# A change to a kernel

A Trainium2 kernel in raw Bass. Each change is traced through the code before it is run; then its result is given, and at the end why.

## The kernel

This version passes the check below. Lines that stand in the diff are not repeated here, as marked.

~~~python
from contextlib import ExitStack
import concourse.bass as bass
from concourse import mybir
F32 = mybir.dt.float32
F32R = mybir.dt.float32r
I32 = mybir.dt.int32
ALU = mybir.AluOpType
ACT = mybir.ActivationFunctionType
AX = mybir.AxisListType
ENG = mybir.EngineType
def cond_resid_kernel(nc, x, idx, w0, Wg, Wu, Wd, A_in, B_all, A_down, out):
    S, C, D = x.shape
    N, R2, BW = B_all.shape
    R = R2 // 2
    I = Wg.shape[1]
    P = 128
    SG = P // C
    G = S // SG
    K = D // P
    CH = 512
    NC = I // CH
    T = CH // P
    KK = NC * T
# ... lines 24 to 29 stand in the diff
            return ctx.enter_context(nc.sbuf_tensor(name, shape, dt))
        def sem(name):
            return ctx.enter_context(nc.semaphore(name))
        def bank(name):
            return ctx.enter_context(nc.psum_tensor(name, [P, 512], F32))
        idx_i = sb("idx_i", [P, S], I32)
        idx_f = sb("idx_f", [P, G, SG])
        own = sb("own", [P, 2 * SG])
        idx_own = sb("idx_own", [P, G])
        n_row = sb("n_row", [P, N])
        act_warm = sb("act_warm", [P, 1])
        onehot = sb("onehot", [P, G, N])
        idx_sel = sb("idx_sel", [P, G, SG])
        ident = sb("ident", [P, P])
# ... lines 44 to 49 stand in the diff
        xT = sb("xT", [P, G, 4, P])
        xs_hi = sb("xs_hi", [P, 2, 4, P], F32R)
        xs_lo = sb("xs_lo", [P, 2, 4, P], F32R)
        a_raw = sb("a_raw", [P, 2, N, K, R])
        a_grp = sb("a_grp", [P, 2, K, 2, SG, R])
        xa = sb("xa", [P, 2, 2, SG, 2, R])
        w_raw = sb("w_raw", [P, NC, 2, K, CH])
        w_hi = sb("w_hi", [P, 2, K, I], F32R)
        w_lo = sb("w_lo", [P, 2, K, I], F32R)
        row = sb("row", [P, 1], I32)
        row_bit = sb("row_bit", [P, 1], I32)
        is_lo = sb("is_lo", [P, 1])
        sign_lo = sb("sign_lo", [P, 1])
        b_raw = sb("b_raw", [P, 2, 2 * I])
        bd_raw = sb("bd_raw", [P, 2, D])
# ... lines 65 to 71 stand in the diff
        h = sb("h", [P, 2, T, P])
        hT_hi = sb("hT_hi", [P, 2, T, P], F32R)
        hT_lo = sb("hT_lo", [P, 2, T, P], F32R)
        xd = sb("xd", [P, SG, 2, R])
        xd_hi = sb("xd_hi", [P, P], F32R)
        xd_lo = sb("xd_lo", [P, P], F32R)
        out_sb = sb("out_sb", [P, 2, D])
        gate_ps = [bank(f"gate_ps{i}") for i in range(2)]
        up_ps = [bank(f"up_ps{i}") for i in range(2)]
        y_ps = [bank(f"y_ps{i}") for i in range(2)]
        hT_ps = bank("hT_ps")
        side_ps = bank("side_ps")
        def l0_at(g):
            return (gate_ps[g] if g < 2 else side_ps)[:, 0:D]
        def x1T_at(g):
            return (up_ps[g] if g < 2 else side_ps)[:, D:D + K * P]
        def a_at(g):
            return (y_ps[g] if g < 2 else side_ps)[:, 0:2 * LR]
        def xaT_at(g):
            return (hT_ps, side_ps)[min(g, 1)][:, D:D + 2 * P]
        idx_in = sem("idx_in")
        w0_in = sem("w0_in")
        x_in = [sem(f"x_in{i}") for i in range(G // 2)]
        a_in = sem("a_in")
        wg_in = [sem(f"wg_in{c}") for c in range(NC)]
        wu_in = [sem(f"wu_in{c}") for c in range(NC)]
        ad_in = sem("ad_in")
# ... lines 99 to 108 stand in the diff
        consts_ready = sem("consts_ready")
        out_sent = [sem(f"out_sent{i}") for i in range(2)]
        dve_step = sem("dve_step")
# ... lines 112 to 118 stand in the diff
        x1_ready = sem("x1_ready")
        x1T_done = sem("x1T_done")
        x1T_ready = sem("x1T_ready")
        a_grp_ready = sem("a_grp_ready")
        a_done = sem("a_done")
        xa_ready = sem("xa_ready")
        xaT_done = sem("xaT_done")
        xaT_ready = sem("xaT_ready")
        split_hi = sem("split_hi")
# ... lines 128 to 134 stand in the diff
        h_ready = sem("h_ready")
        hT_done = sem("hT_done")
        hT_hi_ready = sem("hT_hi_ready")
        hT_lo_ready = sem("hT_lo_ready")
        down_done = sem("down_done")
        xd_ready = sem("xd_ready")
        xdT_done = sem("xdT_done")
        xd_hi_ready = sem("xd_hi_ready")
        xd_lo_ready = sem("xd_lo_ready")
        y_done = sem("y_done")
        out_ready = sem("out_ready")
# ... lines 146 to 164 stand in the diff
            return slice(LR, LR + D) if g % 2 == 0 else slice(0, D)
        tok = x.rearrange("(g s) c d -> (s c) g d", g=G)
        out_tok = out.rearrange("(g s) c d -> g (s c) d", g=G)
        block = ctx.enter_context(nc.Block())
        def load_x(eng, i):
            eng.dma_start(x_sb[:, 2 * i:2 * i + 2], tok[:, 2 * i:2 * i + 2]).then_inc(x_in[i], 16)
        def load_w(eng, c):
            for m, (W, arrived) in enumerate(((Wg, wg_in), (Wu, wu_in))):
                eng.dma_start(w_raw[:, c, m], W.rearrange("(p k) i -> p k i", k=K)[:, :, c * CH:(c + 1) * CH]
                              ).then_inc(arrived[c], 16)
# ... lines 175 to 181 stand in the diff
                _, ns = nc.values_load_multi_w_load_instructions(
# ... lines 183 to 199 stand in the diff
                    rows = B_all[bass.ds(ns[s], 1), :, 2 * I:BW].rearrange("a r i -> (a r) i")
                    sp.dma_start(bd_raw[s * C:(s + 1) * C, g % 2], rows).then_inc(bd_raw_in[g % 2], 16)
            def store(g):
                sp.wait_ge(out_ready, g + 1)
                sp.dma_start(out_tok[g], out_sb[:, g % 2]).then_inc(out_sent[g % 2], 16)
            gather_b(0)
            gather_b(1)
            for i in range(2, G // 2):
                load_x(sp, i)
            for g in range(G):
                if g + 2 < G:
                    gather_b(g + 2)
                if g >= 2:
                    store(g - 2)
            store(G - 2)
            store(G - 1)
            for b in range(2):
                sp.wait_ge(out_sent[b], 16 * (G // 2))
        @block.gpsimd
        def _(pool):
            pool.memset(ident[:], 0.0).then_inc(ident_step, 1)
# ... lines 221 to 227 stand in the diff
            def adapters(g):
                _, ns = nc.values_load_multi_w_load_instructions(
                    idx_i[0:1, SG * g:SG * (g + 1)], engines=[ENG.Pool], min_val=0, max_val=N - 1,
                    skip_runtime_bounds_check_because="adapter indices are 0..N-1")
                return ns
            def gather_a(g):
                ns = adapters(g)
                if g >= 2:
                    pool.wait_ge(a_done, g - 1)
                for s in range(SG):
                    last = pool.tensor_copy(
                        a_grp[:, g % 2, :, :, s, :],
                        a_raw[:, :, bass.ds(ns[s], 1), :, :].rearrange("p m a k r -> p k (m a) r"))
# ... lines 241 to 256 stand in the diff
            gather_a(2)
            for g in range(G):
                gather_ad(g)
                if g + 3 < G:
# ... lines 261 to 279 stand in the diff
                               ACT.Copy).then_inc(x1T_ready, 1)
            def xaT_out(g):
                act.wait_ge(xaT_done, g + 1)
                act.activation(xT[:, g, K:K + 2], xaT_at(g).rearrange("p (m t) -> p m t", m=2),
                               ACT.Copy).then_inc(xaT_ready, 1)
            def weight_hi(i):
# ... lines 286 to 324 stand in the diff
                    act.wait_ge(h_ready, q - 1)
                act.activation(sg[:, q % 2], gate_ps[q % 2][:], ACT.Silu).then_inc(silu_ready, 1)
            def hidden_hi(q):
                act.wait_ge(hT_done, q + 1)
                if q >= 2:
                    act.wait_ge(down_done, q - 1)
                act.activation(hT_hi[:, q % 2], hT_ps[:].rearrange("p (t n) -> p t n", t=T),
                               ACT.Copy).then_inc(hT_hi_ready, 1)
            def rank_hi(g):
                act.wait_ge(xdT_done, g + 1)
                if g + 3 < G:
                    act.wait_ge(xaT_done, g + 4)
                if g >= 1:
                    act.wait_ge(y_done, g)
                act.activation(xd_hi[:], side_ps[:, 0:P], ACT.Copy).then_inc(xd_hi_ready, 1)
            for q in range(Q + 1):
                g, c = q // NC, q % NC
                if q < Q:
                    silu(q)
                if q >= 1:
                    hidden_hi(q - 1)
                if c == 0 and g + 1 < G:
                    group_hi(g + 1)
                if c == 1 and g >= 1:
# ... lines 349 to 372 stand in the diff
                if g >= 4:
                    pe.wait_ge(xd_lo_ready, g - 3)
                pe.matmul(l0_at(g), w0_diag[:, g].rearrange("p s c -> p (s c)"), x_sb[:, g],
                          start=True, stop=True).then_inc(l0_done, 1)
            def x1_turn(g):
                if g == 0:
                    pe.wait_ge(ident_ready, 1)
                pe.wait_ge(x1_ready, g + 1)
                for k in range(K):
                    mm = pe.transpose(x1T_at(g)[:, k * P:(k + 1) * P], x1[:, g, k], ident[:])
                mm.then_inc(x1T_done, 1)
            def rank_in(g):
                pe.wait_ge(x1T_ready, g + 1)
                pe.wait_ge(a_grp_ready, g + 1)
                for k in range(K):
                    mm = pe.matmul(a_at(g), xT[:, g, k],
                                   a_grp[:, g % 2, k].rearrange("p m s r -> p (m s r)"),
                                   start=(k == 0), stop=(k == K - 1))
                mm.then_inc(a_done, 1)
            def xa_turn(g):
                pe.wait_ge(xa_ready, g + 1)
                for m in range(2):
# ... lines 395 to 419 stand in the diff
                g, c = q // NC, q % NC
                if c == 0:
                    pe.wait_ge(xs_hi_ready, g + 1)
# ... lines 423 to 433 stand in the diff
                    pe.wait_ge(xaT_ready, 1)
                else:
                    pe.wait_ge(hT_hi_ready, q)
                    pe.wait_ge(hT_lo_ready, q)
                for t in range(T):
                    mm = pe.transpose(hT_ps[:, t * P:(t + 1) * P], h[:, q % 2, t], ident[:])
                mm.then_inc(hT_done, 1)
# ... lines 441 to 447 stand in the diff
                    pe.wait_ge(split_hi, WD_SPLIT[c])
                    pe.wait_ge(split_lo, WD_SPLIT[c])
                pe.wait_ge(hT_hi_ready, q + 1)
                pe.wait_ge(hT_lo_ready, q + 1)
                at = 0 if g % 2 == 0 else LR
                ps = y_ps[g % 2][:, 0:LR + D]
                for t in range(T):
                    kk = c * T + t
                    hi, lo = (wdx[:, l, kk, at:at + LR + D] for l in range(2))
                    pe.matmul(ps, hT_hi[:, q % 2, t], hi, start=(kk == 0), stop=False)
                    pe.matmul(ps, hT_hi[:, q % 2, t], lo, start=False, stop=False)
                    mm = pe.matmul(ps, hT_lo[:, q % 2, t], hi, start=False, stop=(kk == KK - 1))
                mm.then_inc(down_done, 1)
            def rank_turn(g):
                pe.wait_ge(xd_ready, g + 1)
                if g >= 1:
                    pe.wait_ge(xd_lo_ready, g)
                if g + 3 < G:
                    pe.wait_ge(xa_ready, g + 4)
                pe.transpose(side_ps[:, 0:P], xd[:].rearrange("p s l r -> p (s l r)"), ident[:]).then_inc(xdT_done, 1)
            def rank_out(g):
                pe.wait_ge(bd_grp_ready, g + 1)
                pe.wait_ge(xd_hi_ready, g + 1)
                pe.wait_ge(xd_lo_ready, g + 1)
                ps = y_ps[g % 2][:, out_cols(g)]
# ... lines 473 to 479 stand in the diff
                    gate(q)
                if q >= 1:
                    hidden_turn(q - 1)
                if c == 0 and n < G:
                    l0(n)
                if c == 1 and g >= 1:
                    rank_turn(g - 1)
                if c == 1 and n < G:
                    xa_turn(n)
                if q < Q:
                    up(q)
                if c == 0 and n < G:
                    x1_turn(n)
                if c == 1 and g >= 1:
                    rank_out(g - 1)
                if q >= 1:
                    down(q - 1)
                if c == 0 and n < G:
                    rank_in(n)
            rank_turn(G - 1)
            rank_out(G - 1)
        @block.vector
        def _(dve):
            steps = 0
            def chain(ins):
                nonlocal steps
# ... lines 506 to 511 stand in the diff
            chain(dve.memset(own[:], 0.0))
# ... lines 513 to 518 stand in the diff
            chain(dve.tensor_tensor(idx_sel[:], idx_f[:], own_g, ALU.mult))
# ... lines 520 to 539 stand in the diff
                                  ALU.add).then_inc(x1_ready, 1)
            def xa_place(g):
                dve.wait_ge(a_done, g + 1)
                if g >= 2:
                    dve.wait_ge(xaT_done, g - 1)
                dve.tensor_tensor(
                    xa[:, g % 2].rearrange("p m s l r -> p (m s) l r"),
                    a_at(g).rearrange("p (j r) -> p j r", r=R).unsqueeze(2)
                    .to_broadcast([P, 2 * SG, 2, R]),
                    own[:].unsqueeze(2).unsqueeze(3).to_broadcast([P, 2 * SG, 2, R]), ALU.mult).then_inc(xa_ready, 1)
            def weight_lo(i):
# ... lines 551 to 584 stand in the diff
                                  hT_hi[:, q % 2].bitcast(F32), ALU.subtract).then_inc(hT_lo_ready, 1)
            def hidden(q):
                dve.wait_ge(silu_ready, q + 1)
                dve.wait_ge(up_done, q + 1)
                if q >= 2:
                    dve.wait_ge(hT_done, q - 1)
                dve.tensor_tensor(h[:, q % 2], up_ps[q % 2][:].rearrange("n (p t) -> n t p", t=T),
                                  sg[:, q % 2].rearrange("n (p t) -> n t p", t=T), ALU.mult).then_inc(h_ready, 1)
            def rank_place(g):
                dve.wait_ge(down_done, NC * (g + 1))
                if g >= 1:
                    dve.wait_ge(xdT_done, g)
                dve.tensor_tensor(
                    xd[:], y_ps[g % 2][:, rank_cols(g)].rearrange("p (s r) -> p s r", s=SG).unsqueeze(2)
                    .to_broadcast([P, SG, 2, R]),
                    own[:, 0:SG].unsqueeze(2).unsqueeze(3).to_broadcast([P, SG, 2, R]), ALU.mult).then_inc(xd_ready, 1)
            def rank_lo(g):
                dve.wait_ge(xd_hi_ready, g + 1)
                if g + 3 < G:
                    dve.wait_ge(xaT_ready, g + 4)
                dve.tensor_tensor(xd_lo[:], side_ps[:, 0:P], xd_hi[:].bitcast(F32), ALU.subtract).then_inc(xd_lo_ready, 1)
            def final(g):
                dve.wait_ge(y_done, g + 1)
                if g >= 2:
                    dve.wait_ge(out_sent[g % 2], 16 * (g // 2))
                dve.tensor_tensor(by_tile(out_sb[:, g % 2]), by_tile(y_ps[g % 2][:, out_cols(g)]), x1[:, g],
                                  ALU.add).then_inc(out_ready, 1)
            for q in range(Q + 1):
                g, c = q // NC, q % NC
                n = g + 2
                if c == 1 and g >= 1:
                    rank_place(g - 1)
                if c == 0 and n < G:
                    x1_add(n)
                if q >= 1:
                    hidden_lo(q - 1)
                if c == 1 and g >= 1:
# ... lines 622 to 640 stand in the diff
            rank_place(G - 1)
            rank_lo(G - 1)
            final(G - 1)
def kernel(x, itok_B_0_7, L0_cond_weights, L1_cond_Wg, L1_cond_Wu, L1_cond_Wd, L1_cond_Ag, L1_cond_Bg,
           L1_cond_Au, L1_cond_Bu, L1_cond_Ad, L1_cond_Bd):
    import numpy as _np
    import concourse.bacc as _bacc
    from concourse import mybir as _mybir
    from concourse.bass_utils import run_bass_kernel_spmd as _run
    P, T = 128, 4
    N, D, R = L1_cond_Ag.shape
    I = L1_cond_Ad.shape[1]
    a_in = _np.stack([L1_cond_Ag, L1_cond_Au]).reshape(2, N, P, D // P, R).transpose(2, 0, 1, 3, 4)
    a_down = _np.reshape(L1_cond_Ad, (N, I // (P * T), P, T, R)).transpose(2, 0, 1, 3, 4).reshape(P, N, I // P, R)
    w0 = _np.transpose(L0_cond_weights, (1, 2, 0))
    C = w0.shape[0]
    b_all = _np.concatenate([L1_cond_Bg, L1_cond_Bu, L1_cond_Bd], axis=2)
    data = {
        "x": x, "idx": itok_B_0_7, "w0": _np.concatenate([w0] * (P // C)),
        "Wg": L1_cond_Wg, "Wu": L1_cond_Wu, "Wd": L1_cond_Wd, "A_in": a_in,
        "B_all": _np.concatenate([b_all, b_all], axis=1), "A_down": a_down,
    }
    nc = _bacc.Bacc("TRN2", target_bir_lowering=False, num_devices=1)
    arrays, args = {}, []
    for name, a in data.items():
        a = _np.ascontiguousarray(a)
        arrays[f"in_{name}"] = a
        args.append(nc.dram_tensor(f"in_{name}", a.shape, _mybir.dt.from_np(a.dtype), kind="ExternalInput").ap())
    args.append(nc.dram_tensor("out_dram", x.shape, _mybir.dt.float32, kind="ExternalOutput").ap())
    cond_resid_kernel(nc, *args)
    r = _run(nc, [arrays], core_ids=[0])
    return r.results[0]["out_dram"]
~~~

## The check

Each version is built for the chip and then run in the instruction-level simulator with its race detector on. The run must end, and the outputs must be finite and agree with the reference within bounds. A version can fail by a data race, a semaphore race, a deadlock, NaN or inf, wrong values, a read of memory that it has not written, or a refusal by the build. The simulator fills memory that was never written with NaN and refuses most reads of bytes that still belong to an earlier tile.

## Change 1, to the kernel above

~~~diff
--- before.py
+++ after.py
@@ -24,6 +24,7 @@
     Q = G * NC
     LR = SG * R
     WX = 2 * LR + D
+    WARM = 14
     assert 2 * LR == P and SG * C == P and 2 * R == C and BW == 2 * I + D
     with ExitStack() as ctx:
         def sb(name, shape, dt=F32):
@@ -44,6 +45,7 @@
         w0_rep = sb("w0_rep", [P, C, N])
         w0_prod = sb("w0_prod", [P, 2, C, N])
         w0_own = sb("w0_own", [P, G, C])
+        pe_warm = sb("pe_warm", [P, P])
         w0_diag = sb("w0_diag", [P, G, SG, C])
         x_sb = sb("x_sb", [P, G, D])
         x1 = sb("x1", [P, G, K, P])
@@ -65,7 +67,7 @@
         b_grp = sb("b_grp", [P, 2, 2 * I], F32R)
         bd_grp = sb("bd_grp", [P, 2, D], F32R)
         ad_raw = sb("ad_raw", [P, N, KK, R])
-        ad_hl = sb("ad_hl", [P, N, 2, KK, R], F32R)
+        ad_grp = sb("ad_grp", [P, 2, KK, SG, R])
         wd_raw = sb("wd_raw", [P, NC, T, D])
         wdx = sb("wdx", [P, 2, KK, WX], F32R)
         sg = sb("sg", [P, 2, CH])
@@ -99,10 +101,8 @@
         wd_in = [sem(f"wd_in{c}") for c in range(NC)]
         b_raw_in = [sem(f"b_raw_in{i}") for i in range(2)]
         bd_raw_in = [sem(f"bd_raw_in{i}") for i in range(2)]
-        b_gate_hi_ready = sem("b_gate_hi_ready")
-        b_gate_ready = sem("b_gate_ready")
-        b_up_hi_ready = sem("b_up_hi_ready")
-        b_up_ready = sem("b_up_ready")
+        b_hi_ready = sem("b_hi_ready")
+        b_ready = sem("b_ready")
         bd_hi_ready = sem("bd_hi_ready")
         bd_grp_ready = sem("bd_grp_ready")
         row_ready = sem("row_ready")
@@ -112,7 +112,7 @@
         ident_step = sem("ident_step")
         ident_ready = sem("ident_ready")
         n_row_ready = sem("n_row_ready")
-        diag_zeroed = sem("diag_zeroed")
+        warm_ready = sem("warm_ready")
         w0_own_ready = sem("w0_own_ready")
         diag_ready = sem("diag_ready")
         l0_done = sem("l0_done")
@@ -128,7 +128,11 @@
         split_lo = sem("split_lo")
         xs_hi_ready = sem("xs_hi_ready")
         xs_lo_ready = sem("xs_lo_ready")
+        x1_hi_ready = sem("x1_hi_ready")
+        x1_lo_ready = sem("x1_lo_ready")
         ad_grp_ready = sem("ad_grp_ready")
+        ad_hi_ready = sem("ad_hi_ready")
+        ad_lo_ready = sem("ad_lo_ready")
         gate_done = sem("gate_done")
         up_done = sem("up_done")
         silu_ready = sem("silu_ready")
@@ -146,19 +150,23 @@
         def w_chunk(mat, c, arrived):
             cols = slice(c * CH, (c + 1) * CH)
             return (w_raw[:, c, mat], w_hi[:, mat, :, cols], w_lo[:, mat, :, cols], (arrived, 16))
+        def b_part(tile, c):
+            return tile.rearrange("p (m i) -> p m i", m=2)[:, :, c * CH:(c + 1) * CH]
         WD = slice(LR, LR + D)
+        OWN = [(0, 1), (1, 2), (2, 4), (4, 6), (6, 8)]
         splits = [
             w_chunk(0, 0, wg_in[0]),
             w_chunk(1, 0, wu_in[0]),
-            (ad_raw[:], ad_hl[:, :, 0], ad_hl[:, :, 1], (ad_in, 16)),
             w_chunk(0, 1, wg_in[1]),
             w_chunk(1, 1, wu_in[1]),
             (wd_raw[:, 0], wdx[:, 0, 0:T, WD], wdx[:, 1, 0:T, WD], (wd_in[0], 16)),
             (wd_raw[:, 1], wdx[:, 0, T:KK, WD], wdx[:, 1, T:KK, WD], (wd_in[1], 16)),
         ]
-        W_SPLIT, AD_SPLIT, WD_SPLIT = {(0, 0): 1, (1, 0): 2, (0, 1): 4, (1, 1): 5}, 3, (6, 7)
+        W_SPLIT, WD_SPLIT = {(0, 0): 1, (1, 0): 2, (0, 1): 3, (1, 1): 4}, (5, 6)
         def by_tile(ap):
             return ap.rearrange("q (p k) -> q k p", k=K)
+        def ad_cols(g):
+            return slice(0, LR) if g % 2 == 0 else slice(LR + D, WX)
         def rank_cols(g):
             return slice(0, LR) if g % 2 == 0 else slice(D, D + LR)
         def out_cols(g):
@@ -175,7 +183,7 @@
         @block.sync
         def _(sp):
             sp.dma_start(idx_i[:], idx.partition_broadcast(P)).then_inc(idx_in, 16)
-            sp.dma_start(w0_rep[:], w0).then_inc(w0_in, 16)
+            load_x(sp, 0)
             load_w(sp, 0)
             sp.wait_ge(idx_in, 16)
             def gather_b(g):
@@ -183,17 +191,17 @@
                     idx_i[0:1, SG * g:SG * (g + 1)], engines=[ENG.SP], min_val=0, max_val=N - 1,
                     skip_runtime_bounds_check_because="adapter indices are 0..N-1")
                 if g >= 2:
-                    sp.wait_ge(b_up_ready, g - 1)
+                    sp.wait_ge(b_ready, NC * (g - 1))
                 for s in range(SG):
                     rows = B_all[bass.ds(ns[s], 1), :, 0:2 * I].rearrange("a r i -> (a r) i")
                     sp.dma_start(b_raw[s * C:(s + 1) * C, g % 2], rows).then_inc(b_raw_in[g % 2], 16)
                 if g == 0:
-                    sp.dma_start(ad_raw[:], A_down).then_inc(ad_in, 16)
                     load_x(sp, 1)
                     load_w(sp, 1)
-                    for c in range(NC):
-                        sp.dma_start(wd_raw[:, c].rearrange("p t d -> p (t d)"),
-                                     Wd.rearrange("(c p t) d -> c p (t d)", c=NC, t=T)[c]).then_inc(wd_in[c], 16)
+                    sp.dma_start(ad_raw[:], A_down).then_inc(ad_in, 16)
+                if g < NC:
+                    sp.dma_start(wd_raw[:, g].rearrange("p t d -> p (t d)"),
+                                 Wd.rearrange("(c p t) d -> c p (t d)", c=NC, t=T)[g]).then_inc(wd_in[g], 16)
                 if g >= 2:
                     sp.wait_ge(bd_grp_ready, g - 1)
                 for s in range(SG):
@@ -221,7 +229,6 @@
             pool.wait_ge(ident_step, 1)
             pool.affine_select(out=ident[:], in_=ident[:], compare_op=ALU.not_equal, fill=1.0, base=0,
                                pattern=[[-1, P]], channel_multiplier=1).then_inc(ident_ready, 1)
-            pool.memset(w0_diag[:], 0.0).then_inc(diag_zeroed, 1)
             pool.iota(row[:], pattern=[[0, 1]], base=0, channel_multiplier=1).then_inc(row_ready, 1)
             pool.wait_ge(idx_in, 16)
             pool.wait_ge(a_in, 16)
@@ -241,16 +248,14 @@
                 last.then_inc(a_grp_ready, 1)
             def gather_ad(g):
                 ns = adapters(g)
-                at = 0 if g % 2 == 0 else LR + D
                 if g == 0:
-                    pool.wait_ge(split_hi, AD_SPLIT)
-                    pool.wait_ge(split_lo, AD_SPLIT)
-                if g >= 2:
-                    pool.wait_ge(down_done, NC * (g - 1))
+                    pool.wait_ge(ad_in, 16)
+                if g >= 2:
+                    pool.wait_ge(ad_lo_ready, g - 1)
                 for s in range(SG):
                     last = pool.tensor_copy(
-                        wdx[:, :, :, at + s * R:at + (s + 1) * R].rearrange("p l t r -> p (l t) r"),
-                        ad_hl[:, bass.ds(ns[s], 1)].rearrange("p a l t r -> p (a l t) r"))
+                        ad_grp[:, g % 2, :, s, :],
+                        ad_raw[:, bass.ds(ns[s], 1)].rearrange("p a t r -> p (a t) r"))
                 last.then_inc(ad_grp_ready, 1)
             gather_a(0)
             gather_a(1)
@@ -261,19 +266,10 @@
                     gather_a(g + 3)
         @block.scalar
         def _(act):
-            load_x(act, 0)
+            act.dma_start(w0_rep[:], w0).then_inc(w0_in, 16)
             act.dma_start(a_raw[:], A_in).then_inc(a_in, 16)
             act.wait_ge(n_row_ready, 1)
             act.activation(act_warm[:], n_row[:, 0:1], ACT.Silu)
-            def diagonal(i):
-                if i == 0:
-                    act.wait_ge(diag_zeroed, 1)
-                act.wait_ge(w0_own_ready, i + 1)
-                gs = slice(2 * i, 2 * i + 2)
-                for s in range(SG):
-                    rows = slice(s * C, (s + 1) * C)
-                    last = act.activation(w0_diag[rows, gs, s, :], w0_own[rows, gs, :], ACT.Copy)
-                last.then_inc(diag_ready, 1)
             def x1T_out(g):
                 act.wait_ge(x1T_done, g + 1)
                 act.activation(xT[:, g, 0:K], x1T_at(g).rearrange("p (k t) -> p k t", k=K),
@@ -286,39 +282,47 @@
                 raw, hi, _, (arrived, count) = splits[i]
                 act.wait_ge(arrived, count)
                 act.activation(hi, raw, ACT.Copy).then_inc(split_hi, 1)
+            def x1_hi_first():
+                act.wait_ge(x1T_ready, 1)
+                act.activation(xs_hi[:, 0, 0:K], xT[:, 0, 0:K], ACT.Copy).then_inc(x1_hi_ready, 1)
             def group_hi(g):
                 act.wait_ge(x1T_ready, g + 1)
                 act.wait_ge(xaT_ready, g + 1)
                 if g >= 2:
                     act.wait_ge(up_done, NC * (g - 1))
-                act.activation(xs_hi[:, g % 2], xT[:, g], ACT.Copy).then_inc(xs_hi_ready, 1)
-            def b_hi(g, mat):
+                k = slice(K, K + 2) if g == 0 else slice(0, K + 2)
+                act.activation(xs_hi[:, g % 2, k], xT[:, g, k], ACT.Copy).then_inc(xs_hi_ready, 1)
+            def b_hi(g, c):
                 act.wait_ge(b_raw_in[g % 2], 16 * SG * (g // 2 + 1))
                 if g == 0:
                     act.wait_ge(consts_ready, 2)
                 if g >= 2:
-                    act.wait_ge((gate_done, up_done)[mat], NC * (g - 1))
-                cols = slice(mat * I, (mat + 1) * I)
-                act.activation(b_grp[:, g % 2, cols], b_raw[:, g % 2, cols], ACT.Copy, scale=sign_lo[:]
-                               ).then_inc((b_gate_hi_ready, b_up_hi_ready)[mat], 1)
+                    act.wait_ge(up_done, NC * (g - 2) + c + 1)
+                act.activation(b_part(b_grp[:, g % 2], c), b_part(b_raw[:, g % 2], c), ACT.Copy, scale=sign_lo[:]
+                               ).then_inc(b_hi_ready, 1)
+            def ad_hi(g):
+                act.wait_ge(ad_grp_ready, g + 1)
+                if g >= 2:
+                    act.wait_ge(down_done, NC * (g - 1))
+                act.activation(wdx[:, 0, :, ad_cols(g)], ad_grp[:, g % 2].rearrange("p t s r -> p t (s r)"),
+                               ACT.Copy).then_inc(ad_hi_ready, 1)
             def bd_hi(g):
                 act.wait_ge(bd_raw_in[g % 2], 16 * SG * (g // 2 + 1))
                 if g >= 2:
                     act.wait_ge(y_done, g - 1)
                 act.activation(bd_grp[:, g % 2], bd_raw[:, g % 2], ACT.Copy, scale=sign_lo[:]).then_inc(bd_hi_ready, 1)
-            diagonal(0)
+            x1T_out(0)
+            x1_hi_first()
             weight_hi(0)
-            x1T_out(0)
             x1T_out(1)
-            diagonal(1)
+            xaT_out(0)
+            group_hi(0)
             weight_hi(1)
-            xaT_out(0)
             xaT_out(1)
-            group_hi(0)
-            for mat in range(2):
-                b_hi(0, mat)
-            for i in (2, 3, 4):
-                weight_hi(i)
+            b_hi(0, 0)
+            weight_hi(2)
+            weight_hi(3)
+            b_hi(0, 1)
             def silu(q):
                 act.wait_ge(gate_done, q + 1)
                 if q >= 2:
@@ -349,24 +353,28 @@
                     rank_hi(g - 1)
                 if c == 1 and g + 2 < G:
                     xaT_out(g + 2)
+                if q == 0:
+                    ad_hi(0)
                 if q in (0, 1):
-                    weight_hi(5 + q)
+                    weight_hi(4 + q)
                 if q == 1:
                     bd_hi(0)
                 if q < Q and g + 1 < G:
                     b_hi(g + 1, c)
                 if c == 1 and g + 1 < G:
+                    ad_hi(g + 1)
+                if c == 1 and g + 1 < G:
                     bd_hi(g + 1)
                 if c == 0 and g + 2 < G:
                     x1T_out(g + 2)
-                if c == 1 and g in (1, 3):
-                    diagonal((g + 3) // 2)
             rank_hi(G - 1)
         @block.tensor
         def _(pe):
             def l0(g):
+                batch = [first for first, _ in OWN]
+                if g in batch:
+                    pe.wait_ge(diag_ready, batch.index(g) + 1)
                 if g % 2 == 0:
-                    pe.wait_ge(diag_ready, g // 2 + 1)
                     pe.wait_ge(x_in[g // 2], 16)
                 if g >= 2:
                     pe.wait_ge(xaT_ready, g)
@@ -395,25 +403,25 @@
                     mm = pe.transpose(xaT_at(g)[:, m * P:(m + 1) * P],
                                       xa[:, g % 2, m].rearrange("p s l r -> p (s l r)"), ident[:])
                 mm.then_inc(xaT_done, 1)
-            for stage in (l0, x1_turn, rank_in, xa_turn):
-                for g in range(2):
-                    stage(g)
-            def half_mlp(q, mat, ps, done):
+            def mlp_part(q, mat, ps):
                 g, c = q // NC, q % NC
                 cols = slice(c * CH, (c + 1) * CH)
                 b = g % 2
                 if g == 0:
                     pe.wait_ge(split_hi, W_SPLIT[mat, c])
+                for k in range(K):
+                    pe.matmul(ps, xs_hi[:, b, k], w_hi[:, mat, k, cols], start=(k == 0), stop=False)
+                    pe.matmul(ps, xs_lo[:, b, k], w_hi[:, mat, k, cols], start=False, stop=False)
+                if g == 0:
                     pe.wait_ge(split_lo, W_SPLIT[mat, c])
                 for k in range(K):
-                    pe.matmul(ps, xs_hi[:, b, k], w_hi[:, mat, k, cols], start=(k == 0), stop=False)
                     pe.matmul(ps, xs_hi[:, b, k], w_lo[:, mat, k, cols], start=False, stop=False)
-                    pe.matmul(ps, xs_lo[:, b, k], w_hi[:, mat, k, cols], start=False, stop=False)
-                if c == 0 and mat == 0:
-                    pe.wait_ge(b_gate_ready, g + 1)
-                if c == 0 and mat == 1:
-                    pe.wait_ge(b_up_ready, g + 1)
-                rows = b_grp[:, b, mat * I + c * CH:mat * I + (c + 1) * CH]
+            def lora_part(q, mat, ps, done):
+                g, c = q // NC, q % NC
+                b = g % 2
+                if mat == 0:
+                    pe.wait_ge(b_ready, q + 1)
+                rows = b_part(b_grp[:, b], c)[:, mat]
                 pe.matmul(ps, xs_hi[:, b, K + mat], rows, start=False, stop=False)
                 pe.matmul(ps, xs_lo[:, b, K + mat], rows, start=False, stop=True).then_inc(done, 1)
             def gate(q):
@@ -423,11 +431,13 @@
                     pe.wait_ge(xs_lo_ready, g + 1)
                 if q >= 2:
                     pe.wait_ge(silu_ready, q - 1)
-                half_mlp(q, 0, gate_ps[q % 2][:], gate_done)
+                mlp_part(q, 0, gate_ps[q % 2][:])
+                lora_part(q, 0, gate_ps[q % 2][:], gate_done)
             def up(q):
                 if q >= 2:
                     pe.wait_ge(h_ready, q - 1)
-                half_mlp(q, 1, up_ps[q % 2][:], up_done)
+                mlp_part(q, 1, up_ps[q % 2][:])
+                lora_part(q, 1, up_ps[q % 2][:], up_done)
             def hidden_turn(q):
                 pe.wait_ge(h_ready, q + 1)
                 if q == 0:
@@ -441,7 +451,7 @@
             def down(q):
                 g, c = q // NC, q % NC
                 if c == 0:
-                    pe.wait_ge(ad_grp_ready, g + 1)
+                    pe.wait_ge(ad_lo_ready, g + 1)
                     if g >= 2:
                         pe.wait_ge(out_ready, g - 1)
                 if g == 0:
@@ -473,7 +483,29 @@
                 pe.matmul(ps, xd_hi[:], bd_grp[:, g % 2], start=False, stop=False, skip_group_check=True)
                 pe.matmul(ps, xd_lo[:], bd_grp[:, g % 2], start=False, stop=True,
                           skip_group_check=True).then_inc(y_done, 1)
-            for q in range(Q + 1):
+            pe.wait_ge(warm_ready, 1)
+            for _ in range(WARM):
+                pe.matmul(side_ps[:, 0:P], pe_warm[:], pe_warm[:], start=True, stop=True)
+            l0(0)
+            x1_turn(0)
+            l0(1)
+            rank_in(0)
+            pe.wait_ge(x1_hi_ready, 1)
+            pe.wait_ge(x1_lo_ready, 1)
+            mlp_part(0, 0, gate_ps[0][:])
+            x1_turn(1)
+            xa_turn(0)
+            mlp_part(0, 1, up_ps[0][:])
+            rank_in(1)
+            pe.wait_ge(xs_hi_ready, 1)
+            pe.wait_ge(xs_lo_ready, 1)
+            lora_part(0, 0, gate_ps[0][:], gate_done)
+            xa_turn(1)
+            lora_part(0, 1, up_ps[0][:], up_done)
+            l0(2)
+            x1_turn(2)
+            rank_in(2)
+            for q in range(1, Q + 1):
                 g, c = q // NC, q % NC
                 n = g + 2
                 if q < Q:
@@ -506,6 +538,7 @@
                 steps += 1
                 ins.then_inc(dve_step, 1)
                 dve.wait_ge(dve_step, steps)
+            dve.memset(pe_warm[:], 0.0).then_inc(warm_ready, 1)
             for n in range(N):
                 last = dve.memset(n_row[:, n:n + 1], float(n))
             last.then_inc(n_row_ready, 1)
@@ -513,6 +546,10 @@
             for s in range(SG):
                 last = dve.memset(own[s * C:(s + 1) * C, s:2 * SG:SG], 1.0)
             chain(last)
+            dve.wait_ge(row_ready, 1)
+            chain(dve.tensor_scalar(row_bit[:], row[:], R, None, ALU.bitwise_and))
+            dve.tensor_scalar(is_lo[:], row_bit[:], 1.0 / R, None, ALU.mult).then_inc(consts_ready, 1)
+            dve.tensor_scalar(sign_lo[:], row_bit[:], -2.0 / R, 1.0, ALU.mult, ALU.add).then_inc(consts_ready, 1)
             dve.wait_ge(idx_in, 16)
             chain(dve.tensor_copy(idx_f[:].rearrange("p g s -> p (g s)"), idx_i[:]))
             own_g = own[:, 0:SG].unsqueeze(1).to_broadcast([P, G, SG])
@@ -520,20 +557,23 @@
             chain(dve.tensor_reduce(idx_own[:], idx_sel[:], AX.X, ALU.add))
             chain(dve.tensor_tensor(onehot[:], idx_own[:].unsqueeze(2).to_broadcast([P, G, N]),
                                     n_row[:].unsqueeze(1).to_broadcast([P, G, N]), ALU.is_equal))
-            dve.wait_ge(row_ready, 1)
-            chain(dve.tensor_scalar(row_bit[:], row[:], R, None, ALU.bitwise_and))
-            dve.tensor_scalar(is_lo[:], row_bit[:], 1.0 / R, None, ALU.mult).then_inc(consts_ready, 1)
-            dve.tensor_scalar(sign_lo[:], row_bit[:], -2.0 / R, 1.0, ALU.mult, ALU.add).then_inc(consts_ready, 1)
             dve.wait_ge(w0_in, 16)
             def own_weights(i):
+                first, end = OWN[i]
                 if i >= 1:
                     dve.wait_ge(w0_own_ready, i)
-                for j in range(2):
+                for g in range(first, end):
                     last = dve.tensor_tensor(
-                        w0_prod[:, j], w0_rep[:],
-                        onehot[:, 2 * i + j].unsqueeze(1).to_broadcast([P, C, N]), ALU.mult)
+                        w0_prod[:, g - first], w0_rep[:],
+                        onehot[:, g].unsqueeze(1).to_broadcast([P, C, N]), ALU.mult)
                 chain(last)
-                dve.tensor_reduce(w0_own[:, 2 * i:2 * i + 2], w0_prod[:], AX.X, ALU.add).then_inc(w0_own_ready, 1)
+                gs = slice(first, end)
+                dve.tensor_reduce(w0_own[:, gs], w0_prod[:, 0:end - first], AX.X, ALU.add).then_inc(w0_own_ready, 1)
+                dve.wait_ge(w0_own_ready, i + 1)
+                shape = [P, end - first, SG, C]
+                dve.tensor_tensor(w0_diag[:, gs], w0_own[:, gs].unsqueeze(2).to_broadcast(shape),
+                                  own[:, 0:SG].unsqueeze(1).unsqueeze(3).to_broadcast(shape),
+                                  ALU.mult).then_inc(diag_ready, 1)
             def x1_add(g):
                 dve.wait_ge(l0_done, g + 1)
                 dve.tensor_tensor(x1[:, g], by_tile(l0_at(g)), by_tile(x_sb[:, g]),
@@ -551,34 +591,44 @@
                 raw, hi, lo, _ = splits[i]
                 dve.wait_ge(split_hi, i + 1)
                 dve.tensor_tensor(lo, raw, hi.bitcast(F32), ALU.subtract).then_inc(split_lo, 1)
-            def b_lo(g, mat):
-                dve.wait_ge((b_gate_hi_ready, b_up_hi_ready)[mat], g + 1)
-                rows = b_grp[:, g % 2, mat * I:(mat + 1) * I]
-                dve.scalar_tensor_tensor(out=rows, in0=b_raw[:, g % 2, mat * I:(mat + 1) * I], scalar=is_lo[:],
-                                         in1=rows.bitcast(F32), op0=ALU.mult, op1=ALU.add
-                                         ).then_inc((b_gate_ready, b_up_ready)[mat], 1)
+            def b_lo(g, c):
+                dve.wait_ge(b_hi_ready, NC * g + c + 1)
+                rows = b_part(b_grp[:, g % 2], c)
+                dve.scalar_tensor_tensor(out=rows, in0=b_part(b_raw[:, g % 2], c), scalar=is_lo[:],
+                                         in1=rows.bitcast(F32), op0=ALU.mult, op1=ALU.add).then_inc(b_ready, 1)
+            def ad_lo(g):
+                dve.wait_ge(ad_hi_ready, g + 1)
+                dve.tensor_tensor(wdx[:, 1, :, ad_cols(g)], ad_grp[:, g % 2].rearrange("p t s r -> p t (s r)"),
+                                  wdx[:, 0, :, ad_cols(g)].bitcast(F32), ALU.subtract).then_inc(ad_lo_ready, 1)
             def bd_lo(g):
                 dve.wait_ge(bd_hi_ready, g + 1)
                 dve.scalar_tensor_tensor(out=bd_grp[:, g % 2], in0=bd_raw[:, g % 2], scalar=is_lo[:],
                                          in1=bd_grp[:, g % 2].bitcast(F32), op0=ALU.mult, op1=ALU.add
                                          ).then_inc(bd_grp_ready, 1)
+            def x1_lo_first():
+                dve.wait_ge(x1_hi_ready, 1)
+                dve.tensor_tensor(xs_lo[:, 0, 0:K], xT[:, 0, 0:K], xs_hi[:, 0, 0:K].bitcast(F32),
+                                  ALU.subtract).then_inc(x1_lo_ready, 1)
             def group_lo(g):
                 dve.wait_ge(xs_hi_ready, g + 1)
-                dve.tensor_tensor(xs_lo[:, g % 2], xT[:, g], xs_hi[:, g % 2].bitcast(F32),
+                k = slice(K, K + 2) if g == 0 else slice(0, K + 2)
+                dve.tensor_tensor(xs_lo[:, g % 2, k], xT[:, g, k], xs_hi[:, g % 2, k].bitcast(F32),
                                   ALU.subtract).then_inc(xs_lo_ready, 1)
             own_weights(0)
             x1_add(0)
+            own_weights(1)
+            x1_lo_first()
             x1_add(1)
-            own_weights(1)
             weight_lo(0)
             xa_place(0)
-            xa_place(1)
             weight_lo(1)
             group_lo(0)
-            for mat in range(2):
-                b_lo(0, mat)
-            for i in (2, 3, 4):
-                weight_lo(i)
+            xa_place(1)
+            b_lo(0, 0)
+            own_weights(2)
+            weight_lo(2)
+            weight_lo(3)
+            b_lo(0, 1)
             def hidden_lo(q):
                 dve.wait_ge(hT_hi_ready, q + 1)
                 dve.tensor_tensor(hT_lo[:, q % 2], hT_ps[:].rearrange("p (t n) -> p t n", t=T),
@@ -622,19 +672,22 @@
                     rank_lo(g - 1)
                 if q < Q:
                     hidden(q)
-                if c == 1 and g in (1, 3):
-                    own_weights((g + 3) // 2)
                 if c == 1 and g >= 1:
                     final(g - 1)
                 if c == 0 and g + 1 < G:
                     group_lo(g + 1)
+                if q == 0:
+                    ad_lo(0)
                 if q in (0, 1):
-                    weight_lo(5 + q)
+                    weight_lo(4 + q)
                 if q == 1:
                     bd_lo(0)
                 if q < Q and g + 1 < G:
                     b_lo(g + 1, c)
+                if c == 0 and g in (1, 3):
+                    own_weights((g + 5) // 2)
                 if c == 1 and g + 1 < G:
+                    ad_lo(g + 1)
                     bd_lo(g + 1)
                 if c == 0 and n < G:
                     xa_place(n)
~~~

### Trace

1. Hunks in order.
 - `WARM = 14`; new SBUF `pe_warm` [128,128].
 - `ad_hl` (F32R) is replaced by `ad_grp` [P,2,KK,SG,R].
 - Semaphores: the four `b_gate_*`/`b_up_*` become `b_hi_ready`, `b_ready`; `diag_zeroed` becomes `warm_ready`; `x1_hi_ready`, `x1_lo_ready`, `ad_hi_ready`, `ad_lo_ready` are new.
 - `b_part`, `OWN`, `ad_cols`; `splits` loses the adapter entry, so `W_SPLIT` and `WD_SPLIT` are renumbered.
 - SP: `load_x(sp, 0)` replaces the `w0_rep` load; `gather_b` waits on `b_ready`; `ad_raw` and `wd_raw` loads move.
 - Pool: the `w0_diag` memset goes; `gather_ad` writes `ad_grp` instead of `wdx`.
 - ACT: loads `w0_rep`; `diagonal` goes; `x1_hi_first`, per-chunk `b_hi` and `ad_hi` arrive; the prologue is reordered.
 - PE: `half_mlp` splits into `mlp_part` and `lora_part`; a warm loop and a hand-written prologue through q=0 and group 2 are added; the loop starts at q=1.
 - DVE: `pe_warm` memset, constants earlier, `own_weights` also writes `w0_diag`, `b_lo` per chunk, `ad_lo`, `x1_lo_first`, and a reordered prologue and loop.

2. Shapes. `2 * LR == P`, `LR = SG * R`, `SG * C == P` and `2 * R == C` hold, so LR=64. `OWN` ends at 8, so G=8. `slice(K, K + 2)` on a tile dimension of 4 gives K=2, D=256. `WD_SPLIT` has two entries and `wg_in[1]` is used, so NC=2, I=1024, T=4, KK=8. `ad_grp` takes 2·8·64·4 = 4096 bytes per partition (SG·R is LR=64) and `pe_warm` 512; `ad_hl` gave back N·2·8·R·4. Growth is small or negative.

3. Split numbering. `splits` now has six entries: w(0,0)=1, w(1,0)=2, w(0,1)=3, w(1,1)=4, wd=5 and 6. ACT runs `weight_hi` 0, 1, 2, 3, then `weight_hi(4 + q)` at q=0,1; DVE does the same with `weight_lo`. The constants agree.

4. Warm-up operands. `dve.memset(pe_warm[:], 0.0).then_inc(warm_ready, 1)` writes every byte, and PE has `pe.wait_ge(warm_ready, 1)` before reading. The output is `side_ps[:, 0:P]`; the next writer of that bank is also PE (`xa_turn(1)`, columns 256:512, as `xaT_at(1)`). The Trainium skill's tensor-engine page says matmuls complete in program order. Closed.

5. `w0_diag` without its memset: are the off-diagonal blocks written? `own_weights` multiplies `w0_own[:, gs]`, broadcast over SG, by `own[:, 0:SG]`, broadcast over C, on all 128 partitions, and writes the whole `w0_diag[:, gs]`. Blocks with `own` 0 become 0. `dve.wait_ge(w0_own_ready, i + 1)` covers the same-engine read. PE waits on `diag_ready` at g=0,1,2,4,6 for counts 1,2,3,4,5. Closed.

6. PSUM reuse at the start. `mlp_part(0, 0, gate_ps[0][:])` overwrites the bank that held `l0_at(0)`. `pe.wait_ge(x1_hi_ready, 1)` follows `x1T_ready`, which follows `x1_ready`, so `x1_add(0)` has read it. `mlp_part(0, 1, up_ps[0][:])` overwrites `x1T_at(0)`, whose reader `x1T_out(0)` is behind that same chain. Closed.

7. The prologue orders of the three engines can now be walked against each other.
 - PE: `l0(0)`, `x1_turn(0)`, `l0(1)`, `rank_in(0)`, waits on `x1_hi_ready` and `x1_lo_ready`, `mlp_part(0,0)`, `x1_turn(1)`, `xa_turn(0)`, `mlp_part(0,1)`, `rank_in(1)`, waits on `xs_hi_ready` and `xs_lo_ready`, `lora_part(0,0)`, `xa_turn(1)`, `lora_part(0,1)`.
 - ACT: `x1T_out(0)`, `x1_hi_first()`, `weight_hi(0)`, `x1T_out(1)`, `xaT_out(0)`, `group_hi(0)`, `weight_hi(1)`, `xaT_out(1)`, `b_hi(0,0)`.
 - DVE: `own_weights(0)`, `x1_add(0)`, `own_weights(1)`, `x1_lo_first()`, `x1_add(1)`, `weight_lo(0)`, `xa_place(0)`, `weight_lo(1)`, `group_lo(0)`, `xa_place(1)`, `b_lo(0,0)`.

8. First part of that walk. `l0(0)` and `x1_add(0)` give `x1_ready`=1, and `x1_turn(0)` and `x1T_out(0)` give `x1T_ready`=1. `x1_hi_first` and `x1_lo_first` raise their semaphores. `rank_in(0)` needs `a_grp_ready` 1 from `gather_a(0)`, which has no `a_done` wait. `mlp_part(0,0)` needs `split_hi` 1 and `split_lo` 1: `weight_hi(0)` needs only its DMA, and `weight_lo(0)` stands after `x1_add(1)`, whose `l0_done` 2 was raised by `l0(1)`. It runs.

9. Second part. `x1_turn(1)` raises `x1T_done` to 2, and ACT passes `x1T_out(1)`. `xa_place(0)` has `a_done` 1 and gives `xa_ready` 1; `xa_turn(0)` gives `xaT_done` 1; `xaT_out(0)`, `group_hi(0)` and `weight_hi(1)` run. `weight_lo(1)` lifts `split_lo` to 2, `mlp_part(0,1)` runs, `rank_in(1)` gives `a_done` 2, and `xa_place(1)` gives `xa_ready` 2. `group_lo(0)` gives `xs_lo_ready` 1. PE now stands at `lora_part(0, 0, gate_ps[0][:], gate_done)`.

10. What does PE need there? In `lora_part`, `if mat == 0: pe.wait_ge(b_ready, q + 1)`, so `b_ready` ≥ 1. The only increment is in `b_lo`, and `b_lo(0,0)` begins with `dve.wait_ge(b_hi_ready, NC * g + c + 1)`, that is 1. `b_hi_ready` is raised only in `b_hi`, and `b_hi(0, 0)` comes on ACT after `xaT_out(1)`. `xaT_out(1)` begins with `act.wait_ge(xaT_done, g + 1)`, that is 2. `xaT_done` is raised only by `xa_turn`; it stands at 1 after `xa_turn(0)`, and `xa_turn(1)` is placed on PE right after the blocked `lora_part(0,0)`.

11. Can the cycle be escaped? Each block is one engine's instruction stream, and the wait holds that stream. The skill's tensor-engine page allows only LDWEIGHTS to be pulled ahead while matmuls stay in program order, so the transposes of `xa_turn(1)` cannot pass. No other `then_inc(xaT_done` or `then_inc(b_ready` is printed; the omitted lines inside `xa_turn` fall between its loop header and its last transpose, whose increment is printed. The cycle is PE (`b_ready`) → DVE (`b_hi_ready`) → ACT (`xaT_done` 2) → PE, independent of timing.

12. The remaining places, briefly. `gather_b(2)` waits for `b_ready` ≥ 2, the two chunks of group 0. `b_hi(2,0)` waits for `up_done` ≥ 1, the last reader of that chunk. `ad_hi(2)` waits for `down_done` ≥ 2, and `gather_ad(2)` for `ad_lo_ready` ≥ 1; both protect their slot. `rank_in(2)` needs `x1T_out(2)` at the end of ACT's q=0 trip, which depends on no later PE work. These counts close.

13. Weighing. Nothing met before the stop shows a race, an unwritten read or an illegal operand. The cycle of step 10 is certain on every schedule, in group 0: PE waits for B rows that ACT prepares only after a transpose which PE issues later. The forecast is a deadlock, with no output written.

Verdict before the run: it deadlocks (chance of passing: 3 in 100).

### Result

The version deadlocked.

~~~text
DeadlockException: Deadlock detected!
simulate(): machine quiescent with 27 timeline(s) still parked — deadlock:
  core 0 I-1124: parked on SemWait { wait: SyncWait { sync_type: semaphore, id: 140, ant_name: Some("xaT_done"), wait_mode: sem_ge_imm, wait_value: Some(2), wait_reg: None }, receive_overhead_ns: 8 }
  core 0 I-1455: parked on SemWait { wait: SyncWait { sync_type: semaphore, id: 119, ant_name: Some("b_ready"), wait_mode: sem_ge_imm, wait_value: Some(1), wait_reg: None }, receive_overhead_ns: 29 }
  core 0 I-2327: parked on SemWait { wait: SyncWait { sync_type: semaphore, id: 118, ant_name: Some("b_hi_ready"), wait_mode: sem_ge_imm, wait_value: Some(1), wait_reg: None }, receive_overhead_ns: 7 }
[cut]
~~~

## Trying a fix

Step 10 found this cycle. The message's `xaT_done` 2, `b_ready` 1 and `b_hi_ready` 1 are the waits of `xaT_out(1)`, `lora_part(0, 0, ...)` and `b_lo(0, 0)`; the rest is cut. `xa_turn(1)` must precede that `lora_part`, since `b_hi(0, 0)` already stands behind `xaT_out(1)`.

~~~diff
--- before.py
+++ after.py
@@ -500,6 +500,6 @@
             pe.wait_ge(xs_hi_ready, 1)
             pe.wait_ge(xs_lo_ready, 1)
+            xa_turn(1)
             lora_part(0, 0, gate_ps[0][:], gate_done)
-            xa_turn(1)
             lora_part(0, 1, up_ps[0][:], up_done)
             l0(2)
~~~

`xa_turn(1)` needs `xa_ready` 2, which follows `rank_in(1)` and `group_lo(0)` without any B rows. ACT then passes `xaT_out(1)` and `b_hi(0, 0)`, and `b_ready` reaches 1. The transposes write `side_ps`, so the open sums in `gate_ps[0]` and `up_ps[0]` are untouched. No count or space changes. The later waits for group 2 and the steady loop close on paper; the risk is a race or a wrong value that the early stop hid. Chance of passing: 87 in 100.

The patched version passed the check.

The pass confirms that this order ends the cycle, and in the simulator it shows no second fault; the patched version was not run on a chip. The swap cures the fault and adds no wait. It gives up only the place of `lora_part(0, 0, ...)` ahead of `xa_turn(1)`. The cause's "must precede" is too strong: `b_hi(0, 0)` before `xaT_out(1)` on ACT would also break the cycle, though that was not run.

## Why change 1 failed

The deciding rule comes from the code: a wait holds its engine's stream, so an increment that depends on a later instruction of that stream can never release it. Before the change, the loop over `(l0, x1_turn, rank_in, xa_turn)` issued both early `xa_turn` calls ahead of any wait for B rows.

A chip would be harmed too: the Trainium skill's page on debugging hangs names an unsatisfiable set of semaphore waits as a cause.

The trace in hindsight. The forecast of a deadlock was right. Steps 9 and 10 decided it, and their conclusions hold; the patched version's pass bears them out.

Step 11 errs in one remark, where it calls lines of `xa_turn` omitted. The kernel listing and the diff's context lines together print it whole, with its single `mm.then_inc(xaT_done, 1)`, so the step's conclusion stands.

Recounted: 2·8·64·4 = 4096 bytes for `ad_grp`, 128·4 = 512 for `pe_warm`; the `OWN` starts 0, 1, 2, 4, 6 give `diag_ready` counts 1 to 5; `b_hi(2, 0)` waits for `up_done` 1. The input shapes are not printed, so step 2 leaves R open; the cycle does not depend on it.

The patched version keeps the lines cleared in steps 4, 5, 6 and 12, so its pass agrees with those closings in the simulator.

To carry over. When one engine's prologue is reordered by hand, walk all engines' issue orders together: for each wait, find the increment that meets it and check that nothing on its path needs an instruction placed after that wait on the waiting engine.
